# A change to a kernel

A Trainium2 kernel in Tile for eight cores. Each change is traced through the code before it is run; then its result is given, and at the end why.

## The inputs

From the reference program:

~~~python
kernel_name = 'mk_xattn_seq_d2_seqx_r2_630cf9'
~~~

The reference program's inputs, by name, type and shape, before any split over the cores:

~~~text
x: bfloat16 [32, 224, 512]
ctx_512: bfloat16 [32, 750, 256]
L0_xattn_Wq: bfloat16 [512, 512]
L0_xattn_bq: bfloat16 [512]
L0_xattn_Wk: bfloat16 [256, 512]
L0_xattn_bk: bfloat16 [512]
L0_xattn_Wv: bfloat16 [256, 512]
L0_xattn_bv: bfloat16 [512]
L0_xattn_gamma: bfloat16 [512]
L0_xattn_beta: bfloat16 [512]
L1_xattn_Wq: bfloat16 [512, 512]
L1_xattn_bq: bfloat16 [512]
L1_xattn_Wk: bfloat16 [256, 512]
L1_xattn_bk: bfloat16 [512]
L1_xattn_Wv: bfloat16 [256, 512]
L1_xattn_bv: bfloat16 [512]
L1_xattn_gamma: bfloat16 [512]
L1_xattn_beta: bfloat16 [512]
~~~

## The kernel

This version passes the check below.

~~~python
import math
import concourse.bass as bass
from concourse import mybir
from concourse.libnrt import (
    PhysicalAddress,
    get_dma_mask_from_physical,
    logical_to_physical_core_id,
)
from concourse.masks import make_identity
AF = mybir.ActivationFunctionType
ALU = mybir.AluOpType
BF = mybir.dt.bfloat16
F32 = mybir.dt.float32
PSUM = bass.MemoryType.PSUM
NB = 4
T = 224
TH = 112
M = 750
MP = 125
NJ = 6
E = 512
L = 256
SCALE = 1.0 / math.sqrt(E)
EPS = 1e-6
def input_shard_spec():
    b = (("core_a", "core_b", "hbm"), None, None)
    return {"x": b, "ctx_512": b}
def kernel(tc, ins, outs):
    nc = tc.nc
    out = outs[0]
    nc.scalar.preload_act_table_set("natural_log_exp_and_others")
    with (
        tc.tile_pool(name="const", bufs=1) as cp,
        tc.tile_pool(name="work", bufs=2) as wp,
        tc.tile_pool(name="ps", bufs=1, space=PSUM) as pp,
    ):
        wq, wk, wv, bkc, gb, bb = {}, {}, {}, {}, {}, {}
        W = {(l, n): ins[f"L{l}_xattn_{n}"][:] for l in (0, 1) for n in ("Wq", "Wk", "Wv", "bk", "bv", "gamma", "beta")}
        for l in (0, 1):
            wq[l] = cp.tile([128, 4, E], BF, name=f"wq{l}")
            wk[l] = cp.tile([128, 2, E], BF, name=f"wk{l}")
            wv[l] = cp.tile([128, 2, E], BF, name=f"wv{l}")
            bkc[l] = cp.tile([128, 4], BF, name=f"bkc{l}")
            gb[l] = cp.tile([TH, E], BF, name=f"gb{l}")
            bb[l] = cp.tile([TH, E], BF, name=f"bb{l}")
        gcol = cp.tile([128, 4], BF, name="gcol")
        xn = cp.tile([113, 2 * NB, E], BF, name="xn")
        yn = cp.tile([113, 2 * NB, E], BF, name="yn")
        cn = cp.tile([MP, NB, NJ, L], BF, name="cn")
        def load_w(l):
            nc.sync.dma_start(out=wk[l][:], in_=W[l, "Wk"].rearrange("(k p) e -> p k e", p=128))
            nc.sync.dma_start(out=bkc[l][:], in_=W[l, "bk"].rearrange("(k p) -> p k", p=128))
            nc.sync.dma_start(out=wq[l][:], in_=W[l, "Wq"].rearrange("(k p) e -> p k e", p=128))
        def load_b(b):
            nc.sync.dma_start(out=xn[0:TH, 2 * b:2 * b + 2, :], in_=ins["x"][b].rearrange("(h p) e -> p h e", p=TH))
            nc.sync.dma_start(out=cn[:, b], in_=ins["ctx_512"][b].rearrange("(j p) l -> p j l", p=MP))
        with tc.manual_schedule(engines={mybir.EngineType.PE, mybir.EngineType.Activation, mybir.EngineType.DVE}):
            wz = cp.tile([128, 512], BF, name="wz")
            nc.vector.memset(wz[:], 0.0)
            wps = pp.tile([128, 512], F32, name="tr", bufs=1)
            for _ in range(9):
                nc.tensor.matmul(wps[:], wz[:, 0:128], wz[:], start=True, stop=True)
            load_w(0)
            load_b(0)
            load_b(1)
            nc.sync.dma_start(out=wv[0][:], in_=W[0, "Wv"].rearrange("(k p) e -> p k e", p=128))
            nc.gpsimd.dma_start(out=xn[TH:113, :, :], in_=W[0, "bv"].unsqueeze(0).unsqueeze(0).to_broadcast([1, 2 * NB, E]))
            nc.gpsimd.dma_start(out=yn[TH:113, :, :], in_=W[1, "bv"].unsqueeze(0).unsqueeze(0).to_broadcast([1, 2 * NB, E]))
            nc.gpsimd.dma_start(out=gcol[:], in_=W[0, "gamma"].rearrange("(k p) -> p k", p=128))
            load_b(2)
            load_b(3)
            load_w(1)
            for l in (0, 1):
                if l == 1:
                    nc.sync.dma_start(out=wv[1][:], in_=W[1, "Wv"].rearrange("(k p) e -> p k e", p=128))
                nc.sync.dma_start(out=gb[l][:], in_=W[l, "gamma"].unsqueeze(0).to_broadcast([TH, E]))
                nc.sync.dma_start(out=bb[l][:], in_=W[l, "beta"].unsqueeze(0).to_broadcast([TH, E]))
            idn = cp.tile([128, 128], BF, name="idn")
            make_identity(nc, idn[:])
            ipat = cp.tile([113, 2, TH], BF, name="ipat")
            for h in range(2):
                nc.vector.tensor_copy(ipat[:, h, :], idn[0:113, 0:TH])
            ipat_fix = ipat
            epsc = cp.tile([128, 1], F32, name="epsc")
            nc.vector.memset(epsc[:], EPS)
            rz = [cp.tile([MP, NJ, 113], BF, name=f"rz{i}") for i in range(2)]
            for t in rz:
                nc.vector.memset(t[:], 0.0)
            ctxT = cp.tile([128, NB, 2, NJ, 128], BF, name="ctxT")
            xT = [cp.tile([128, 4, NB * T], BF, name=f"xT{l}") for l in (0, 1)]
            def tpose(dst, src, on_act):
                if on_act:
                    nc.scalar.activation(dst, src, AF.Copy)
                else:
                    nc.vector.tensor_copy(dst, src)
            A = [cp.tile([128, 4, L], BF, name=f"A{l}") for l in (0, 1)]
            arep = [cp.tile([128, 4, 128], BF, name=f"arep{l}") for l in (0, 1)]
            wT = {}
            def w_tk(l):
                wqT = wp.tile([128, 4, 4, 128], BF, name="wqT")
                wkT = wp.tile([128, 4, L + 1], BF, name="wkT")
                wT[l] = (wqT, wkT)
                tk = pp.tile([128, 4, L], BF, name="tr", bufs=1)
                for ft in range(4):
                    for lt in range(2):
                        nc.tensor.transpose(tk[:, ft, lt * 128:lt * 128 + 128], wk[l][:, lt, ft * 128:ft * 128 + 128], idn[:])
                nc.vector.tensor_copy(wkT[:, 0:2, 0:L], tk[:, 0:2, :])
                nc.scalar.activation(wkT[:, 2:4, 0:L], tk[:, 2:4, :], AF.Copy)
                nc.vector.tensor_copy(wkT[:, :, L], bkc[l][:])
            def w_tq(l, q):
                wqT = wT[l][0]
                tq = pp.tile([128, 2, 4, 128], BF, name="pr", bufs=2)
                for i in range(2):
                    for ft in range(4):
                        et = 2 * q + i
                        nc.tensor.transpose(tq[:, i, ft, :], wq[l][:, et, ft * 128:ft * 128 + 128], idn[:])
                nc.vector.tensor_copy(wqT[:, 2 * q], tq[:, 0])
                nc.scalar.activation(wqT[:, 2 * q + 1], tq[:, 1], AF.Copy)
            def w_a(l, et):
                wqT, wkT = wT[l]
                if l == 0:
                    ap = pp.tile([128, 512], F32, name="qk", bufs=1) if et % 2 == 0 else pp.tile([128, 512], F32, name="pc", bufs=1)
                else:
                    ap = pp.tile([128, 512], F32, name="tr", bufs=1)
                for ft in range(4):
                    nc.tensor.matmul(ap[:, 0:L + 1], wqT[:, et, ft, :], wkT[:, ft, :], start=(ft == 0), stop=(ft == 3))
                if l == 0:
                    nc.scalar.activation(A[l][:, et, :], ap[:, 0:L], AF.Copy)
                    nc.vector.tensor_copy(arep[l][:, et, :], ap[:, L:L + 1].to_broadcast([128, 128]))
                else:
                    nc.vector.tensor_scalar(A[l][:, et, :], ap[:, 0:L], gcol[:, et:et + 1], None, op0=ALU.mult)
                    nc.vector.tensor_scalar(arep[l][:, et, :], ap[:, L:L + 1].to_broadcast([128, 128]),
                                            gcol[:, et:et + 1], None, op0=ALU.mult)
            def prep_x(b):
                t = pp.tile([128, 4, 2, TH], BF, name="tr", bufs=1)
                for h in range(2):
                    for et in range(4):
                        nc.tensor.transpose(t[:, et, h, :], xn[0:TH, 2 * b + h, et * 128:et * 128 + 128], idn[0:TH, 0:TH])
                nc.vector.tensor_copy(xT[0][:, :, b * T:b * T + T], t[:].rearrange("p e h t -> p e (h t)"))
            def prep_c(b, lt, on_act):
                t = pp.tile([128, 8, 128], BF, name="pr", bufs=2)
                for j in range(NJ):
                    nc.tensor.transpose(t[:, j, 0:MP], cn[:, b, j, lt * 128:lt * 128 + 128], idn[0:MP, 0:MP])
                tpose(ctxT[:, b, lt, :, 0:MP], t[:, 0:NJ, 0:MP], on_act)
            class Step:
                def __init__(self, l, b):
                    self.l, self.b = l, b
                def q(self):
                    l, b = self.l, self.b
                    qk = pp.tile([128, 2, T], F32, name="qk", bufs=1)
                    for lt in range(2):
                        for et in range(4):
                            nc.tensor.matmul(qk[:, lt, :], A[l][:, et, lt * 128:lt * 128 + 128],
                                             xT[l][:, et, b * T:b * T + T], start=(et == 0), stop=(et == 3))
                    sp = pp.tile([128, 512], F32, name="sp", bufs=1)
                    for et in range(4):
                        nc.tensor.matmul(sp[:, 0:T], arep[l][:, et, :], xT[l][:, et, b * T:b * T + T],
                                         start=(et == 0), stop=(et == 3))
                    self.qkT = wp.tile([128, 2, T], BF, name="qkT")
                    nc.scalar.activation(self.qkT[:], qk[:], AF.Copy)
                    self.sb = wp.tile([128, T], F32, name="sb")
                    nc.scalar.activation(self.sb[:], sp[:, 0:T], AF.Copy)
                    self.lo = wp.tile([MP, NJ, T], F32, name="lo")
                    self.nm = wp.tile([MP, NJ], F32, name="nm")
                    self.zs = wp.tile([MP, NJ], F32, name="zs")
                    self.P = wp.tile([MP, NJ, T], BF, name="P")
                    self.lg = {}
                def logits(self, jp):
                    lg = self.lg[jp] = pp.tile([MP, 2, 256], F32, name="lg", bufs=2)
                    for i in range(2):
                        j = 2 * jp + i
                        for lt in range(2):
                            nc.tensor.matmul(lg[:, i, 0:T], ctxT[:, self.b, lt, j, 0:MP], self.qkT[:, lt, :],
                                             start=(lt == 0), stop=(lt == 1))
                def ttr(self, j):
                    nc.vector.tensor_tensor_reduce(self.lo[:, j, :], self.lg[j // 2][:, j % 2, 0:T], self.sb[0:MP, :],
                                                   -SCALE, 3.0e38, op0=ALU.add, op1=ALU.min,
                                                   accum_out=self.nm[:, j:j + 1])
                def ex(self, j):
                    nc.scalar.activation(self.P[:, j, :], self.lo[:, j, :], AF.Exp, bias=self.nm[:, j:j + 1], scale=-1.0,
                                         accum_out=self.zs[:, j:j + 1])
                def rc(self):
                    self.r = wp.tile([MP, NJ], F32, name="r")
                    nc.vector.reciprocal(self.r[:], self.zs[:])
                    self.rz = rz[self.b % 2]
                    nc.vector.tensor_copy(self.rz[:, :, TH], self.r[:])
                    self.cs_t = wp.tile([MP, NJ, L], BF, name="cs")
                def cs(self, j):
                    nc.vector.tensor_scalar(self.cs_t[:, j, :], cn[:, self.b, j, :], self.r[:, j:j + 1], None, op0=ALU.mult)
                def p1(self):
                    p1 = pp.tile([128, 512], F32, name="sp", bufs=1)
                    for j in range(NJ):
                        nc.tensor.matmul(p1[0:113, 0:T], self.rz[:, j, :], self.P[:, j, :],
                                         start=(j == 0), stop=(j == NJ - 1))
                    self.lm = wp.tile([113, 2, TH], BF, name="lm")
                    nc.vector.tensor_tensor(self.lm[:], p1[0:113, 0:T].rearrange("p (h t) -> p h t", h=2), ipat[:],
                                            op=ALU.add)
                def pc(self, lt):
                    if lt == 0:
                        self.pc_t = pp.tile([128, 2, T], F32, name="pc", bufs=1)
                    for j in range(NJ):
                        nc.tensor.matmul(self.pc_t[:, lt, :], self.cs_t[:, j, lt * 128:lt * 128 + 128], self.P[:, j, :],
                                         start=(j == 0), stop=(j == NJ - 1))
                def pcev(self):
                    self.pcT = wp.tile([128, 2, T], BF, name="pcT")
                    nc.scalar.activation(self.pcT[:], self.pc_t[:], AF.Copy)
                def pr(self, h):
                    l, b = self.l, self.b
                    res = xn if l == 0 else yn
                    if h == 0:
                        self.st = wp.tile([TH, 2, 6], F32, name="st")
                        self.mv = wp.tile([TH, 2, 2], F32, name="mv")
                        self.rs_t = wp.tile([TH, 2], F32, name="rs")
                        self.nmr = wp.tile([TH, 2], F32, name="nmr")
                        self.n = wp.tile([TH, 2, E], BF, name="n")
                        self.prs = {}
                    pr = self.prs[h] = pp.tile([TH, E], F32, name="pr", bufs=2)
                    nc.tensor.matmul(pr[:], self.lm[:, h, :], res[:, 2 * b + h, :], start=True, stop=False)
                    for lt in range(2):
                        nc.tensor.matmul(pr[:], self.pcT[:, lt, h * TH:h * TH + TH], wv[l][:, lt, :],
                                         start=False, stop=(lt == 1))
                def bn(self, h):
                    nc.vector.bn_stats(self.st[:, h, :], self.prs[h][:])
                    nc.vector.bn_aggr(self.mv[:, h, :], self.st[:, h, :])
                def rs(self, h0=0, h1=2):
                    rs, mv = self.rs_t[:, h0:h1], self.mv[:, h0:h1]
                    nc.scalar.activation(rs, mv[:, :, 1], AF.Ln, bias=epsc[0:TH, :])
                    nc.scalar.activation(rs, rs, AF.Exp, scale=-0.5)
                    nc.vector.scalar_tensor_tensor(self.nmr[:, h0:h1], mv[:, :, 0], -1.0, rs, op0=ALU.mult, op1=ALU.mult)
                def norm(self, h):
                    nc.scalar.activation(self.n[:, h, :], self.prs[h][:], AF.Identity, bias=self.nmr[:, h:h + 1],
                                         scale=self.rs_t[:, h:h + 1])
                def ntr(self):
                    t = pp.tile([128, 4, 2, TH], BF, name="tr", bufs=1)
                    for h in range(2):
                        for et in range(4):
                            nc.tensor.transpose(t[:, et, h, :], self.n[:, h, et * 128:et * 128 + 128], idn[0:TH, 0:TH])
                    nc.vector.tensor_copy(xT[1][:, :, self.b * T:self.b * T + T], t[:].rearrange("p e h t -> p e (h t)"))
                def affine(self, h, eng):
                    g = wp.tile([TH, E], BF, name="g")
                    eng.tensor_tensor(g[:], self.n[:, h, :], gb[self.l][:], op=ALU.mult)
                    if self.l == 0:
                        dst = yn[0:TH, 2 * self.b + h, :]
                    else:
                        p = [p for p in pieces[self.b] if p[0] <= h < p[1]][0]
                        dst = fin[self.b, p][:, h - p[0], :]
                    eng.tensor_tensor(dst, g[:], bb[self.l][:], op=ALU.add)
            pieces = {b: [(0, 2)] for b in range(NB)}
            pieces[NB - 1] = [(0, 1), (1, 2)]
            recv = {(b, p): cp.tile([TH, 8, p[1] - p[0], E], BF, name=f"recv{b}_{p[0]}") for b in range(NB) for p in pieces[b]}
            keys = list(recv)
            fin = {(b, p): cp.tile([TH, p[1] - p[0], E], BF, name=f"fin{b}_{p[0]}") for b, p in keys}
            def send(cc, b, pc):
                key = (b, pc)
                h0, h1 = pc
                rv, sem = recv[key], cc.sems[keys.index(key)]
                for arm in tc.SwitchCoreId([mybir.EngineType.Pool, mybir.EngineType.SP], n=128):
                    me = arm.logical % 8
                    base = arm.logical - me
                    root = logical_to_physical_core_id(base, arm.node_id_4)
                    if me:
                        pa = PhysicalAddress.from_phys(root, node_id=arm.node_id_4)
                        cc.remote_dma(rv[:, me], fin[key][:], remote_sem=sem, pid=pa.pnc,
                                      routing_id=pa.rid,
                                      dma_engine_mask=get_dma_mask_from_physical(arm.pa.phys, root))
                    else:
                        if key == keys[0]:
                            cc.wait_entry_barrier(synchronizes=[t[:] for t in recv.values()])
                        n_inc = 0
                        for k in range(1, 8):
                            src = logical_to_physical_core_id(base + k, arm.node_id_4)
                            n_inc += bin(get_dma_mask_from_physical(src, root)).count("1")
                        ov = out[:].rearrange("(r b) (h p) e -> p r b h e", b=NB, p=TH)
                        nc.sync.dma_start(out=ov[:, 0, b, h0:h1], in_=fin[key][:])
                        cc.wait_inc(sem, n_inc, acquire=[rv[:]])
                        for h in range(h0, h1):
                            nc.sync.dma_start(out=ov[:, 1:8, b, h], in_=rv[:, 1:8, h - h0])
            S = [Step(0, b) for b in range(NB)] + [Step(1, b) for b in range(NB)]
            w_tk(0)
            w_tq(0, 0)
            w_tq(0, 1)
            prep_x(0)
            for et in range(4):
                w_a(0, et)
            prep_c(0, 0, False)
            prep_c(0, 1, True)
            S[0].q()
            prep_x(1)
            prep_c(1, 0, False)
            prep_c(1, 1, True)
            with tc.collective(replica_groups=[list(range(8))], shared_outs=[t[:] for t in recv.values()],
                               sems=len(keys)) as cc:
                for i in range(-1, 8):
                    nx = S[i + 1] if i + 1 < 8 else None
                    cu = S[i] if i >= 0 else None
                    pv = S[i - 1] if i >= 1 else None
                    qq = S[i + 2] if i + 2 < 8 else None
                    if nx:
                        nx.logits(0)
                        nx.logits(1)
                        nx.ttr(0)
                        nx.ex(0)
                    if pv:
                        pv.rs()
                    if nx:
                        nx.ttr(1)
                        nx.ex(1)
                    if cu:
                        cu.p1()
                    if pv:
                        pv.norm(0)
                    if nx:
                        nx.ttr(2)
                        nx.ex(2)
                    if cu:
                        cu.pc(0)
                    if pv:
                        pv.norm(1)
                    if nx:
                        nx.logits(2)
                        nx.ttr(3)
                        nx.ex(3)
                        nx.ttr(4)
                        nx.ttr(5)
                    if cu:
                        cu.pc(1)
                        cu.pcev()
                    if nx:
                        nx.ex(4)
                        nx.ex(5)
                    if pv:
                        if pv.l == 0:
                            pv.ntr()
                            pv.affine(0, nc.gpsimd)
                            pv.affine(1, nc.gpsimd)
                        else:
                            pv.affine(0, nc.gpsimd)
                            pv.affine(1, nc.vector)
                            for p in pieces[pv.b]:
                                send(cc, pv.b, p)
                    if i == -1:
                        prep_x(2)
                        prep_c(2, 0, False)
                        prep_c(2, 1, True)
                    if i == 0:
                        prep_x(3)
                        prep_c(3, 0, False)
                        prep_c(3, 1, True)
                    if i == 1:
                        w_tk(1)
                        w_tq(1, 0)
                        w_tq(1, 1)
                        for et in range(4):
                            w_a(1, et)
                    if qq:
                        qq.q()
                    if nx:
                        nx.rc()
                        for j in range(3):
                            nx.cs(j)
                    if cu:
                        cu.pr(0)
                        cu.bn(0)
                        cu.pr(1)
                    if nx:
                        for j in range(3, 6):
                            nx.cs(j)
                    if cu:
                        cu.bn(1)
                la = S[7]
                for h, p in enumerate(pieces[NB - 1]):
                    la.rs(h, h + 1)
                    la.norm(h)
                    la.affine(h, nc.vector)
                    send(cc, NB - 1, p)
~~~

## The check

Each version is built for the chip and then run in the instruction-level simulator with its race detector on. The run must end, and the outputs must be finite and agree with the reference within bounds. A version can fail by a data race, a semaphore race, a deadlock, NaN or inf, wrong values, a read of memory that it has not written, or a refusal by the build. The simulator fills memory that was never written with NaN and refuses most reads of bytes that still belong to an earlier tile. Tile gives a tile its slot at its first write; tiles of one tag take their slots in the order in which the code first writes them, while other ready work may be reordered; a deadlock over slots is found when the kernel is built.

## Change 1, to the kernel above

~~~diff
--- before.py
+++ after.py
@@ -54,7 +54,7 @@
         def load_b(b):
             nc.sync.dma_start(out=xn[0:TH, 2 * b:2 * b + 2, :], in_=ins["x"][b].rearrange("(h p) e -> p h e", p=TH))
             nc.sync.dma_start(out=cn[:, b], in_=ins["ctx_512"][b].rearrange("(j p) l -> p j l", p=MP))
-        with tc.manual_schedule(engines={mybir.EngineType.PE, mybir.EngineType.Activation, mybir.EngineType.DVE}):
+        with tc.manual_schedule(engines={mybir.EngineType.PE, mybir.EngineType.Activation, mybir.EngineType.DVE, mybir.EngineType.Pool}):
             wz = cp.tile([128, 512], BF, name="wz")
             nc.vector.memset(wz[:], 0.0)
             wps = pp.tile([128, 512], F32, name="tr", bufs=1)
@@ -68,8 +68,8 @@
             nc.gpsimd.dma_start(out=yn[TH:113, :, :], in_=W[1, "bv"].unsqueeze(0).unsqueeze(0).to_broadcast([1, 2 * NB, E]))
             nc.gpsimd.dma_start(out=gcol[:], in_=W[0, "gamma"].rearrange("(k p) -> p k", p=128))
             load_b(2)
+            load_w(1)
             load_b(3)
-            load_w(1)
             for l in (0, 1):
                 if l == 1:
                     nc.sync.dma_start(out=wv[1][:], in_=W[1, "Wv"].rearrange("(k p) e -> p k e", p=128))
@@ -96,6 +96,7 @@
             A = [cp.tile([128, 4, L], BF, name=f"A{l}") for l in (0, 1)]
             arep = [cp.tile([128, 4, 128], BF, name=f"arep{l}") for l in (0, 1)]
             wT = {}
+            banks = {"lg": 2, "qk": 1, "sp": 1, "pc": 1, "pr": 2, "tr": 1}
             def w_tk(l):
                 wqT = wp.tile([128, 4, 4, 128], BF, name="wqT")
                 wkT = wp.tile([128, 4, L + 1], BF, name="wkT")
@@ -104,44 +105,47 @@
                 for ft in range(4):
                     for lt in range(2):
                         nc.tensor.transpose(tk[:, ft, lt * 128:lt * 128 + 128], wk[l][:, lt, ft * 128:ft * 128 + 128], idn[:])
-                nc.vector.tensor_copy(wkT[:, 0:2, 0:L], tk[:, 0:2, :])
-                nc.scalar.activation(wkT[:, 2:4, 0:L], tk[:, 2:4, :], AF.Copy)
-                nc.vector.tensor_copy(wkT[:, :, L], bkc[l][:])
-            def w_tq(l, q):
+                def ev():
+                    nc.vector.tensor_copy(wkT[:, 0:2, 0:L], tk[:, 0:2, :])
+                    nc.scalar.activation(wkT[:, 2:4, 0:L], tk[:, 2:4, :], AF.Copy)
+                    nc.vector.tensor_copy(wkT[:, :, L], bkc[l][:])
+                return ev
+            def w_tq(l, q, bank):
                 wqT = wT[l][0]
-                tq = pp.tile([128, 2, 4, 128], BF, name="pr", bufs=2)
+                tq = pp.tile([128, 2, 4, 128], BF, name=bank, bufs=banks[bank])
                 for i in range(2):
                     for ft in range(4):
                         et = 2 * q + i
                         nc.tensor.transpose(tq[:, i, ft, :], wq[l][:, et, ft * 128:ft * 128 + 128], idn[:])
-                nc.vector.tensor_copy(wqT[:, 2 * q], tq[:, 0])
-                nc.scalar.activation(wqT[:, 2 * q + 1], tq[:, 1], AF.Copy)
-            def w_a(l, et):
+                def ev():
+                    nc.vector.tensor_copy(wqT[:, 2 * q], tq[:, 0])
+                    nc.scalar.activation(wqT[:, 2 * q + 1], tq[:, 1], AF.Copy)
+                return ev
+            def w_a(l, et, bank):
                 wqT, wkT = wT[l]
-                if l == 0:
-                    ap = pp.tile([128, 512], F32, name="qk", bufs=1) if et % 2 == 0 else pp.tile([128, 512], F32, name="pc", bufs=1)
-                else:
-                    ap = pp.tile([128, 512], F32, name="tr", bufs=1)
+                ap = pp.tile([128, 512], F32, name=bank, bufs=banks[bank])
                 for ft in range(4):
                     nc.tensor.matmul(ap[:, 0:L + 1], wqT[:, et, ft, :], wkT[:, ft, :], start=(ft == 0), stop=(ft == 3))
-                if l == 0:
-                    nc.scalar.activation(A[l][:, et, :], ap[:, 0:L], AF.Copy)
-                    nc.vector.tensor_copy(arep[l][:, et, :], ap[:, L:L + 1].to_broadcast([128, 128]))
-                else:
-                    nc.vector.tensor_scalar(A[l][:, et, :], ap[:, 0:L], gcol[:, et:et + 1], None, op0=ALU.mult)
-                    nc.vector.tensor_scalar(arep[l][:, et, :], ap[:, L:L + 1].to_broadcast([128, 128]),
-                                            gcol[:, et:et + 1], None, op0=ALU.mult)
+                def ev():
+                    if l == 0:
+                        nc.scalar.activation(A[l][:, et, :], ap[:, 0:L], AF.Copy)
+                        nc.vector.tensor_copy(arep[l][:, et, :], ap[:, L:L + 1].to_broadcast([128, 128]))
+                    else:
+                        nc.scalar.activation(A[l][:, et, :], ap[:, 0:L], AF.Copy, scale=gcol[:, et:et + 1])
+                        nc.vector.tensor_scalar(arep[l][:, et, :], ap[:, L:L + 1].to_broadcast([128, 128]),
+                                                gcol[:, et:et + 1], None, op0=ALU.mult)
+                return ev
             def prep_x(b):
                 t = pp.tile([128, 4, 2, TH], BF, name="tr", bufs=1)
                 for h in range(2):
                     for et in range(4):
                         nc.tensor.transpose(t[:, et, h, :], xn[0:TH, 2 * b + h, et * 128:et * 128 + 128], idn[0:TH, 0:TH])
-                nc.vector.tensor_copy(xT[0][:, :, b * T:b * T + T], t[:].rearrange("p e h t -> p e (h t)"))
-            def prep_c(b, lt, on_act):
-                t = pp.tile([128, 8, 128], BF, name="pr", bufs=2)
+                return lambda: nc.vector.tensor_copy(xT[0][:, :, b * T:b * T + T], t[:].rearrange("p e h t -> p e (h t)"))
+            def prep_c(b, lt, on_act, bank="tr"):
+                t = pp.tile([128, 8, 128], BF, name=bank, bufs=banks[bank])
                 for j in range(NJ):
                     nc.tensor.transpose(t[:, j, 0:MP], cn[:, b, j, lt * 128:lt * 128 + 128], idn[0:MP, 0:MP])
-                tpose(ctxT[:, b, lt, :, 0:MP], t[:, 0:NJ, 0:MP], on_act)
+                return lambda: tpose(ctxT[:, b, lt, :, 0:MP], t[:, 0:NJ, 0:MP], on_act)
             class Step:
                 def __init__(self, l, b):
                     self.l, self.b = l, b
@@ -156,6 +160,9 @@
                     for et in range(4):
                         nc.tensor.matmul(sp[:, 0:T], arep[l][:, et, :], xT[l][:, et, b * T:b * T + T],
                                          start=(et == 0), stop=(et == 3))
+                    self.qk_t, self.s_t = qk, sp
+                def qev(self):
+                    qk, sp = self.qk_t, self.s_t
                     self.qkT = wp.tile([128, 2, T], BF, name="qkT")
                     nc.scalar.activation(self.qkT[:], qk[:], AF.Copy)
                     self.sb = wp.tile([128, T], F32, name="sb")
@@ -179,12 +186,14 @@
                 def ex(self, j):
                     nc.scalar.activation(self.P[:, j, :], self.lo[:, j, :], AF.Exp, bias=self.nm[:, j:j + 1], scale=-1.0,
                                          accum_out=self.zs[:, j:j + 1])
-                def rc(self):
-                    self.r = wp.tile([MP, NJ], F32, name="r")
-                    nc.vector.reciprocal(self.r[:], self.zs[:])
-                    self.rz = rz[self.b % 2]
+                def rc(self, j0, j1):
+                    if j0 == 0:
+                        self.r = wp.tile([MP, NJ], F32, name="r")
+                        self.rz = rz[self.b % 2]
+                        self.cs_t = wp.tile([MP, NJ, L], BF, name="cs")
+                    nc.vector.reciprocal(self.r[:, j0:j1], self.zs[:, j0:j1])
+                def rzc(self):
                     nc.vector.tensor_copy(self.rz[:, :, TH], self.r[:])
-                    self.cs_t = wp.tile([MP, NJ, L], BF, name="cs")
                 def cs(self, j):
                     nc.vector.tensor_scalar(self.cs_t[:, j, :], cn[:, self.b, j, :], self.r[:, j:j + 1], None, op0=ALU.mult)
                 def p1(self):
@@ -192,6 +201,9 @@
                     for j in range(NJ):
                         nc.tensor.matmul(p1[0:113, 0:T], self.rz[:, j, :], self.P[:, j, :],
                                          start=(j == 0), stop=(j == NJ - 1))
+                    self.p1_t = p1
+                def lmev(self):
+                    p1 = self.p1_t
                     self.lm = wp.tile([113, 2, TH], BF, name="lm")
                     nc.vector.tensor_tensor(self.lm[:], p1[0:113, 0:T].rearrange("p (h t) -> p h t", h=2), ipat[:],
                                             op=ALU.add)
@@ -222,11 +234,10 @@
                 def bn(self, h):
                     nc.vector.bn_stats(self.st[:, h, :], self.prs[h][:])
                     nc.vector.bn_aggr(self.mv[:, h, :], self.st[:, h, :])
-                def rs(self, h0=0, h1=2):
-                    rs, mv = self.rs_t[:, h0:h1], self.mv[:, h0:h1]
-                    nc.scalar.activation(rs, mv[:, :, 1], AF.Ln, bias=epsc[0:TH, :])
-                    nc.scalar.activation(rs, rs, AF.Exp, scale=-0.5)
-                    nc.vector.scalar_tensor_tensor(self.nmr[:, h0:h1], mv[:, :, 0], -1.0, rs, op0=ALU.mult, op1=ALU.mult)
+                def rs(self, h):
+                    rs, mv = self.rs_t[:, h:h + 1], self.mv[:, h, :]
+                    nc.gpsimd.tensor_scalar(rs, mv[:, 1:2], EPS, -0.5, op0=ALU.add, op1=ALU.pow)
+                    nc.gpsimd.tensor_scalar(self.nmr[:, h:h + 1], mv[:, 0:1], rs, -1.0, op0=ALU.mult, op1=ALU.mult)
                 def norm(self, h):
                     nc.scalar.activation(self.n[:, h, :], self.prs[h][:], AF.Identity, bias=self.nmr[:, h:h + 1],
                                          scale=self.rs_t[:, h:h + 1])
@@ -235,7 +246,8 @@
                     for h in range(2):
                         for et in range(4):
                             nc.tensor.transpose(t[:, et, h, :], self.n[:, h, et * 128:et * 128 + 128], idn[0:TH, 0:TH])
-                    nc.vector.tensor_copy(xT[1][:, :, self.b * T:self.b * T + T], t[:].rearrange("p e h t -> p e (h t)"))
+                    return lambda: nc.vector.tensor_copy(xT[1][:, :, self.b * T:self.b * T + T],
+                                                         t[:].rearrange("p e h t -> p e (h t)"))
                 def affine(self, h, eng):
                     g = wp.tile([TH, E], BF, name="g")
                     eng.tensor_tensor(g[:], self.n[:, h, :], gb[self.l][:], op=ALU.mult)
@@ -276,100 +288,106 @@
                         for h in range(h0, h1):
                             nc.sync.dma_start(out=ov[:, 1:8, b, h], in_=rv[:, 1:8, h - h0])
             S = [Step(0, b) for b in range(NB)] + [Step(1, b) for b in range(NB)]
-            w_tk(0)
-            w_tq(0, 0)
-            w_tq(0, 1)
-            prep_x(0)
+            w_tk(0)()
+            ev = [w_tq(0, 0, "pr"), w_tq(0, 1, "pr")]
+            ev.append(prep_x(0))
+            for e in ev:
+                e()
             for et in range(4):
-                w_a(0, et)
-            prep_c(0, 0, False)
-            prep_c(0, 1, True)
+                w_a(0, et, ("qk", "pc", "lg", "lg")[et])()
+            ev = [prep_c(0, 0, False, "pr"), prep_c(0, 1, True, "pr")]
             S[0].q()
-            prep_x(1)
-            prep_c(1, 0, False)
-            prep_c(1, 1, True)
+            for e in ev:
+                e()
+            S[0].qev()
+            fill = {
+                0: [lambda: prep_x(1), lambda: prep_c(1, 0, True), lambda: prep_c(1, 1, False), lambda: prep_x(2),
+                    lambda: prep_c(2, 0, True), lambda: prep_c(2, 1, False)],
+                1: [lambda: prep_x(3), lambda: w_tk(1), lambda: w_tq(1, 0, "tr"), lambda: w_tq(1, 1, "tr")],
+                2: [lambda: S[0].ntr(), lambda: prep_c(3, 0, True), lambda: prep_c(3, 1, False),
+                    lambda: w_a(1, 0, "tr"), lambda: w_a(1, 1, "tr")],
+                3: [lambda: w_a(1, 2, "tr"), lambda: w_a(1, 3, "tr"), lambda: None, lambda: S[1].ntr()],
+                4: [lambda: None, lambda: None, lambda: S[2].ntr()],
+                5: [lambda: None, lambda: None, lambda: S[3].ntr()],
+            }
             with tc.collective(replica_groups=[list(range(8))], shared_outs=[t[:] for t in recv.values()],
                                sems=len(keys)) as cc:
-                for i in range(-1, 8):
-                    nx = S[i + 1] if i + 1 < 8 else None
-                    cu = S[i] if i >= 0 else None
-                    pv = S[i - 1] if i >= 1 else None
-                    qq = S[i + 2] if i + 2 < 8 else None
+                for k in range(9):
+                    nx = S[k] if k < 8 else None
+                    pv = S[k - 1] if k >= 1 else None
+                    qq = S[k + 1] if k + 1 < 8 else None
+                    fl = list(fill.get(k, []))
+                    pend = []
+                    def filler():
+                        while pend:
+                            pend.pop()()
+                        if fl:
+                            e = fl.pop(0)()
+                            if e:
+                                pend.append(e)
+                    last = k == 8
+                    if pv:
+                        pv.lmev()
+                        pv.pcev()
                     if nx:
                         nx.logits(0)
                         nx.logits(1)
-                        nx.ttr(0)
-                        nx.ex(0)
-                    if pv:
-                        pv.rs()
-                    if nx:
-                        nx.ttr(1)
-                        nx.ex(1)
-                    if cu:
-                        cu.p1()
+                    if not pv:
+                        filler()
+                    if nx:
+                        for j in range(4):
+                            nx.ttr(j)
+                            nx.ex(j)
+                    if pv:
+                        pv.pr(0)
+                        pv.bn(0)
+                        pv.rs(0)
+                    filler()
+                    if nx:
+                        nx.logits(2)
                     if pv:
                         pv.norm(0)
                     if nx:
-                        nx.ttr(2)
-                        nx.ex(2)
-                    if cu:
-                        cu.pc(0)
-                    if pv:
-                        pv.norm(1)
-                    if nx:
-                        nx.logits(2)
-                        nx.ttr(3)
-                        nx.ex(3)
                         nx.ttr(4)
                         nx.ttr(5)
-                    if cu:
-                        cu.pc(1)
-                        cu.pcev()
-                    if nx:
                         nx.ex(4)
                         nx.ex(5)
-                    if pv:
-                        if pv.l == 0:
-                            pv.ntr()
-                            pv.affine(0, nc.gpsimd)
-                            pv.affine(1, nc.gpsimd)
-                        else:
-                            pv.affine(0, nc.gpsimd)
-                            pv.affine(1, nc.vector)
+                        nx.rc(0, 4)
+                        nx.cs(0)
+                    if pv:
+                        pv.pr(1)
+                        pv.bn(1)
+                        pv.rs(1)
+                    filler()
+                    if nx:
+                        for j in range(1, 4):
+                            nx.cs(j)
+                    if pv:
+                        pv.norm(1)
+                    if qq:
+                        qq.q()
+                    if nx:
+                        nx.rc(4, 6)
+                        nx.cs(4)
+                        nx.cs(5)
+                        nx.rzc()
+                    if qq:
+                        qq.qev()
+                    filler()
+                    if nx:
+                        nx.pc(0)
+                    filler()
+                    if nx:
+                        nx.pc(1)
+                    filler()
+                    if nx:
+                        nx.p1()
+                    filler()
+                    filler()
+                    assert not fl and not pend
+                    if pv:
+                        for h in range(2):
+                            pv.affine(h, nc.vector if last else nc.gpsimd)
+                        if pv.l == 1:
                             for p in pieces[pv.b]:
                                 send(cc, pv.b, p)
-                    if i == -1:
-                        prep_x(2)
-                        prep_c(2, 0, False)
-                        prep_c(2, 1, True)
-                    if i == 0:
-                        prep_x(3)
-                        prep_c(3, 0, False)
-                        prep_c(3, 1, True)
-                    if i == 1:
-                        w_tk(1)
-                        w_tq(1, 0)
-                        w_tq(1, 1)
-                        for et in range(4):
-                            w_a(1, et)
-                    if qq:
-                        qq.q()
-                    if nx:
-                        nx.rc()
-                        for j in range(3):
-                            nx.cs(j)
-                    if cu:
-                        cu.pr(0)
-                        cu.bn(0)
-                        cu.pr(1)
-                    if nx:
-                        for j in range(3, 6):
-                            nx.cs(j)
-                    if cu:
-                        cu.bn(1)
-                la = S[7]
-                for h, p in enumerate(pieces[NB - 1]):
-                    la.rs(h, h + 1)
-                    la.norm(h)
-                    la.affine(h, nc.vector)
-                    send(cc, NB - 1, p)
~~~

### Trace

1. Hunks in order.
 - Pool joins the `manual_schedule` engines.
 - `load_w(1)` moves ahead of `load_b(3)` on the sync queue.
 - `banks` lists the PSUM tags: lg 2, qk 1, sp 1, pc 1, pr 2, tr 1, which is eight in all.
 - `w_tk`, `w_tq`, `w_a`, `prep_x`, `prep_c` and `ntr` now issue only TensorE work and return a closure that evacuates PSUM. `w_a(1, …)` writes A on ScalarE with a `gcol` scale.
 - `q` is split into `q` and `qev`, `p1` into `p1` and `lmev`, and `rc` into `rc(j0, j1)` and `rzc`.
 - `rs(h)` moves to GpSimd with add and pow.
 - The main loop becomes `for k in range(9)`, with `fill` lists drained by `filler()`.

2. PSUM tags. Does any tile exceed one 2 KiB bank or add a bank? `tq` [128,2,4,128] BF is 2048 bytes. `w_a` tiles are 512 F32, or 2048 bytes. `prep_c` tiles are 8·128·2 = 2048 bytes, and `prep_x` tiles 4·2·112·2 = 1792. The counts sum to eight banks, so the space fits.

3. Prologue. `w_tk(0)()` evacuates at once. Two `w_tq` tiles take both pr slots, `prep_x(0)` takes tr, and all three closures run before `w_a(0, …)`. Each `w_a(0, et, …)()` evacuates at once into `A[0]` and `arep[0]`. `S[0].q()` then reads complete `A[0]`, `arep[0]` and `xT[0]` columns 0:224. The `prep_c(0)` closures run before the first logits. This part closes.

4. How many filler calls does a trip make, and where? At k=0 there is one extra call under `if not pv`. Every trip then has seven:
 - #1 after `pv.rs(0)`
 - #2 after `pv.rs(1)`
 - #3 after `qq.qev()`
 - #4 after `nx.pc(0)`
 - #5 after `nx.pc(1)`
 - #6 and #7 after `nx.p1()`

 `qq.q()` lies between #2 and #3. A filler first runs `pend.pop()()`, then issues the next item and queues its closure. An item issued in call n is therefore evacuated in call n+1.

5. k=0: the extra call issues `prep_x(1)`. #1 evacuates it and issues `prep_c(1,0)`; #2 evacuates that and issues `prep_c(1,1)`. `S[1].q()` then reads `xT[0]` columns 224:448, already written. #3, #4 and #5 issue `prep_x(2)`, `prep_c(2,0)` and `prep_c(2,1)`; #6 empties `pend`. The assert holds, and S[1]'s logits at k=1 find `ctxT` filled.

6. k=1: #1 issues `prep_x(3)`, #2 `w_tk(1)`, #3 and #4 the two `w_tq`, and #5 drains. `S[2].q()` reads the `xT[0]` columns evacuated at k=0. k=2: #1 issues `S[0].ntr`, whose `n` was finished by `norm(0)` and `norm(1)` at k=1. #2 evacuates it and issues `prep_c(3,0)`, then `S[3].q()` reads layer 0 data, all written. #3 issues `prep_c(3,1)`, #4 `w_a(1,0)`, #5 `w_a(1,1)`, and #6 drains. After k=2, `A[1]` and `arep[1]` hold et = 0 and 1.

7. k=3: qq is S[4], the first layer 1 step, and `fill[3]` is w_a(1,2), w_a(1,3), None, S[1].ntr. #1 issues the `w_a(1,2)` matmuls. #2 runs that closure, writing et = 2, then issues the `w_a(1,3)` matmuls and leaves their closure in `pend`. Is et = 3 written before `qq.q()`? The next statements are `nx.cs(j)` for 1 to 3, `pv.norm(1)` and `qq.q()`; none of them runs `pend`. The closure runs only in #3, after `qq.qev()`.

8. `S[4].q()` runs `for et in range(4)` with `A[l][:, et, lt * 128:lt * 128 + 128]` as the stationary operand and l = 1, then the same with `arep[l][:, et, :]`. At et = 3 it reads `A[1][:, 3, :]` and `arep[1][:, 3, :]`. Who else writes those bytes? `A[1]` and `arep[1]` come from cp, which has bufs=1, each under its own name, and their only writer is the `w_a(1, et)` closure. There is no memset. Dependencies follow the order the code traces, so the later write waits on this read. TensorE also keeps the written order under `manual_schedule`.

9. What does the read give? The bytes were never written, so the simulator holds NaN there. Every output column of `qk` and `sp` sums over et = 3. Both tiles feed `qkT` and `sb`, and through them logits, exponentials, `P` and layer 1 of batch 0. The path does not depend on timing.

10. Other layer 1 steps. S[1].ntr at k=3 #4 is drained before `S[5].q()` at k=4. S[2].ntr at k=4 #3 precedes `S[6].q()` at k=5, and S[3].ntr at k=5 #3 precedes `S[7].q()` at k=6. Only the et = 3 weights are late.

11. Softmax tail. `rc(0,4)` follows ex 0 to 5, `rc(4,6)` precedes `cs(4)`, and `rzc` precedes `p1`. The sp tag goes from qq's tile, read by `qev`, to the `p1` tile, read by `lmev` at the next trip before the next `q`. The order is consistent, so no slot cycle appears.

12. New operands. `rs` on GpSimd touches only SBUF tiles `mv`, `rs_t` and `nmr`, so the no-PSUM rule in the Trainium skill's GPSIMD page is kept. The skill does not say whether GpSimd accepts pow or whether ScalarE takes a bf16 [128,1] scale. No printed line refuses either, so a build refusal stays only possible.

13. Weighing. A build refusal over pow or the bf16 scale is possible but unsupported. The read of `A[1][:, 3, :]` in `S[4].q()` ahead of its write is certain on every schedule, and the simulator holds NaN in those bytes. The forecast is NaN on the way, with a refused unwritten read as the nearest alternative name.

Verdict before the run: it produces NaN or inf (chance of passing: 4 in 100).

### Result

The version was refused by the build.

~~~text
AssertionError: tensor_scalar on nc.gpsimd: op0=add and op1=pow must each be one of bypass, add, subtract, mult, max, min, is_equal, is_gt, is_ge, is_le, is_lt, the Pool engine's TENSOR_SCALAR op set (neuron-cc: NCC_IXCG966 "Instruction engine check failed (Pool)"; a bit-vector op pair is a Vector-engine-only form there, NCC_IBIR766). not_equal and the bit-vector ops run on nc.vector.tensor_scalar; divide, pow, mod and abs_max on neither engine's tensor_scalar
~~~

## Trying a fix

The message refuses a `tensor_scalar` on nc.gpsimd with op0=add and op1=pow. Only `rs(h)` has that pair: `nc.gpsimd.tensor_scalar(rs, mv[:, 1:2], EPS, -0.5, op0=ALU.add, op1=ALU.pow)`, first built at k=1 by `pv.rs(0)`. The list names add and mult but not pow, and the message bars pow from the Vector engine's tensor_scalar too. A repair can use another inverse square root: Ln with bias `epsc`, then Exp with scale -0.5, both in the loaded table set. The `nmr` line uses mult twice and stays on GpSimd. Building stopped before the fault of steps 7 to 9 could show: `S[4].q()` precedes the closure of `w_a(1, 3, "tr")`. All four closures must run before that q, so one item moves from `fill[3]` to `fill[2]`, which has a spare call.

~~~diff
--- before.py
+++ after.py
@@ -237,5 +237,6 @@
                 def rs(self, h):
                     rs, mv = self.rs_t[:, h:h + 1], self.mv[:, h, :]
-                    nc.gpsimd.tensor_scalar(rs, mv[:, 1:2], EPS, -0.5, op0=ALU.add, op1=ALU.pow)
+                    nc.scalar.activation(rs, mv[:, 1:2], AF.Ln, bias=epsc[0:TH, :])
+                    nc.scalar.activation(rs, rs, AF.Exp, scale=-0.5)
                     nc.gpsimd.tensor_scalar(self.nmr[:, h:h + 1], mv[:, 0:1], rs, -1.0, op0=ALU.mult, op1=ALU.mult)
                 def norm(self, h):
@@ -306,6 +307,6 @@
                 1: [lambda: prep_x(3), lambda: w_tk(1), lambda: w_tq(1, 0, "tr"), lambda: w_tq(1, 1, "tr")],
                 2: [lambda: S[0].ntr(), lambda: prep_c(3, 0, True), lambda: prep_c(3, 1, False),
-                    lambda: w_a(1, 0, "tr"), lambda: w_a(1, 1, "tr")],
-                3: [lambda: w_a(1, 2, "tr"), lambda: w_a(1, 3, "tr"), lambda: None, lambda: S[1].ntr()],
+                    lambda: w_a(1, 0, "tr"), lambda: w_a(1, 1, "tr"), lambda: w_a(1, 2, "tr")],
+                3: [lambda: w_a(1, 3, "tr"), lambda: None, lambda: None, lambda: S[1].ntr()],
                 4: [lambda: None, lambda: None, lambda: S[2].ntr()],
                 5: [lambda: None, lambda: None, lambda: S[3].ntr()],
~~~

No pow remains. At k=2 call #6 issues `w_a(1, 2, "tr")` and #7 empties `pend`, so the assert holds. At k=3 call #1 issues et = 3 and #2 evacuates it before `S[4].q()`; `S[1].ntr` stays in #4. No tile is added, and the tr slot is always evacuated before its next use. The open risk is a refusal of the bf16 `gcol` scale on ScalarE or of the pointer scalar on GpSimd, which the first refusal would have hidden. Chance of passing: 66 in 100.

The patched version stopped with an error in the simulator.

~~~text
concourse.bass_interp.WorkerFailure: Worker process crashed during simulation: 1 (exit code 1), 2 (exit code 1), 3 (exit code 1), 4 (exit code 1), 5 (exit code 1), 6 (exit code 1), 7 (exit code 1), 8 (exit code 1)
Worker 1 raised AssertionError: InstActivation's scale access pattern must be float32, not bfloat16
(The other workers' errors are in this exception's `raised`, and on stderr.)
~~~

### A second try, on top of the first

The refusal of pow is gone: the version now builds and stops in the simulator at another line of change 1, which the refusal had hidden. The message says that an InstActivation has a bfloat16 access pattern as scale where float32 is required. Among the activations only `nc.scalar.activation(A[l][:, et, :], ap[:, 0:L], AF.Copy, scale=gcol[:, et:et + 1])` has one: `gcol` is a BF tile, while `rs_t`, and the biases `nmr`, `nm` and `epsc`, are F32. Before the change `gcol` went only to `nc.vector.tensor_scalar`, which took it. The repair must supply the same four columns as F32. A cast by DVE in the closure of `w_tk(1)` is traced at k=1, before the first `w_a(1, et)` closure, and leaves A on ScalarE. A wider `gcol` tile would instead make its DMA cast.

~~~diff
--- before.py
+++ after.py
@@ -45,4 +45,5 @@
             bb[l] = cp.tile([TH, E], BF, name=f"bb{l}")
         gcol = cp.tile([128, 4], BF, name="gcol")
+        gcf = cp.tile([128, 4], F32, name="gcf")
         xn = cp.tile([113, 2 * NB, E], BF, name="xn")
         yn = cp.tile([113, 2 * NB, E], BF, name="yn")
@@ -110,4 +111,6 @@
                     nc.scalar.activation(wkT[:, 2:4, 0:L], tk[:, 2:4, :], AF.Copy)
                     nc.vector.tensor_copy(wkT[:, :, L], bkc[l][:])
+                    if l == 1:
+                        nc.vector.tensor_copy(gcf[:], gcol[:])
                 return ev
             def w_tq(l, q, bank):
@@ -132,5 +135,5 @@
                         nc.vector.tensor_copy(arep[l][:, et, :], ap[:, L:L + 1].to_broadcast([128, 128]))
                     else:
-                        nc.scalar.activation(A[l][:, et, :], ap[:, 0:L], AF.Copy, scale=gcol[:, et:et + 1])
+                        nc.scalar.activation(A[l][:, et, :], ap[:, 0:L], AF.Copy, scale=gcf[:, et:et + 1])
                         nc.vector.tensor_scalar(arep[l][:, et, :], ap[:, L:L + 1].to_broadcast([128, 128]),
                                                 gcol[:, et:et + 1], None, op0=ALU.mult)
~~~

The scale becomes an F32 [128, 1] column holding the same values, written by DVE before ScalarE reads it, with the wait made by Tile. The tile `gcf` needs 16 bytes of data per partition and no PSUM bank. The reordered trips keep every PSUM evacuation ahead of its slot's next use. What remains is a fault later than this instruction, since the simulator had not reached the layer 1 steps. Chance of passing: 83 in 100.

The patched version passed the check.

The run confirms that the pow-free `rs`, the moved `w_a` items and the F32 scale `gcf` pass together; none was tested alone, nor was the patched version run on a chip. The patch cures the faults. It moves only the inverse square root of `rs` back to ScalarE, leaves the `nmr` line on GpSimd, and adds a DVE cast. "The repair must supply the same four columns as F32" is too strong: the earlier `nc.vector.tensor_scalar` write of `A[1]` was another place to mend.

## Why change 1 failed

The rule comes from the build's message: each op of a `tensor_scalar` on `nc.gpsimd` must belong to the Pool engine's set for that instruction. It concerns the form of the operation, so no schedule avoids it. The kernel before the change was protected because it formed the value with `AF.Ln` and `AF.Exp` on ScalarE.

The second run showed another rule: an access pattern given to an activation as scale must be float32. Before the change `gcol` was read only by VectorE, which the Trainium skill's VectorE page lets read a [P, 1] operand at its own dtype.

The late et = 3 weights break a third rule: a closure that evacuates PSUM has to be traced before the matmuls that read its result. The old `w_a(1, et)` evacuated at once, for all four et, before any layer 1 `q`.

On a chip. The build refuses this version, so no program exists and nothing reaches a chip.

The trace in hindsight. Step 12 went wrong. It reached both lines that the runs refused, then let them rest because "No printed line refuses either". Only the memory of the operands of `rs` was checked; the pair `op0=ALU.add, op1=ALU.pow` was not tested as an instruction form. The original `rs`, built from `AF.Ln` and `AF.Exp`, showed that pow was new to this kernel. In the same way every earlier access pattern used as an activation's scale or bias was an F32 tile, so the bf16 `gcol` was new there.

Step 13 then ranked a fault seen only when a program runs above one that would stop the build.

Steps 7 and 8 hold by the printed code, but the fault they find was never seen in a run: the build stopped first, and the first try already moved `w_a(1, 2, "tr")` to the end of `fill[2]`. The patched version passed with that order, and its filler counts satisfied the assert.

To carry over. When a change moves arithmetic to another engine, check its form there before tracing values: each `op0` and `op1` of a GpSimd `tensor_scalar` against that engine's op set, pow above all, and the dtype of each scale access pattern of an activation. A possible build refusal comes first in time, ahead of any fault that needs the program to run.
